# Rescheduling of the feed-forward phase: chunk loads, operand splits, bias adds, and output-weight fetches and splits spread over the chunk loop

A Trainium2 kernel in Tile, reviewed for correctness before it was run.

## The reference

~~~python
import numpy as np
import jax
import jax.numpy as jnp
def _softmax(x, axis=-1):
    return jax.nn.softmax(x, axis=axis)
def _gelu(x):
    return jax.nn.gelu(x, approximate=True)
def _silu(x):
    return jax.nn.silu(x)
def _sigmoid(x):
    return jax.nn.sigmoid(x)
def _layernorm(x, axis=-1, eps=1e-05):
    m = jnp.mean(x, axis=axis, keepdims=True)
    v = jnp.var(x, axis=axis, keepdims=True)
    return (x - m) / jnp.sqrt(v + eps)
def _scatter_add(tgt, idx, src, axis=0):
    return tgt.at[idx].add(src)
def _segment_sum(src, seg, n):
    return jax.ops.segment_sum(src, seg, n)
kernel_name = 'mk_gnn_preln_d1_gnn_r16_673c24'
def setup_inputs(seed: int=0):
    np.random.seed(seed)
    _w = jnp.asarray
    def _rec_inputs():
        import jax
        import jax.numpy as jnp
        _gk = jax.random.key(seed)
        x = 7.22e-05 + 1 * jax.random.normal(jax.random.fold_in(_gk, 1), (1024, 512), jnp.float32)
        src = jax.random.randint(jax.random.fold_in(_gk, 2), (16384,), 0, 1024, jnp.int32)
        dst = jax.random.randint(jax.random.fold_in(_gk, 3), (16384,), 0, 1024, jnp.int32)
        _o = jnp.argsort(dst, stable=True)
        src = src[_o]
        dst = dst[_o]
        return (x, src, dst)
    x, src, dst = _rec_inputs()
    def _L0_gnn_setup():
        import jax, jax.numpy as jnp
        import numpy as np
        N, D, BS, M, DC, H, DH, L, E = (1024, 512, 16, 256, 512, 8, 64, 4, 16384)
        EPS = 1e-05
        def _ln(x, w, b):
            mu = jnp.mean(x, -1, keepdims=True)
            var = jnp.var(x, -1, keepdims=True)
            return (x - mu) * jax.lax.rsqrt(var + EPS) * w + b
        def _gcn(x, src, dst, W, b, n):
            deg = jax.ops.segment_sum(jnp.ones_like(src, dtype=x.dtype), dst, num_segments=n)
            dinv = jnp.where(deg > 0, deg ** (-0.5), 0.0)
            norm = dinv[src] * dinv[dst]
            h = x @ W
            out = jax.ops.segment_sum(h[src] * norm[:, None], dst, num_segments=n)
            return out + b
        def _attn(xf, cond, Wq, Wk, Wv, Wo):
            n, d = xf.shape
            xb = xf.reshape(BS, n // BS, d)
            q = (xb @ Wq).reshape(BS, -1, H, DH)
            k = (cond @ Wk).reshape(BS, -1, H, DH)
            v = (cond @ Wv).reshape(BS, -1, H, DH)
            att = jnp.einsum('bnhd,bmhd->bhnm', q, k) * DH ** (-0.5)
            w = jax.nn.softmax(att, axis=-1)
            o = jnp.einsum('bhnm,bmhd->bnhd', w, v).reshape(BS, -1, H * DH)
            return (o @ Wo).reshape(n, d)
        key = jax.random.key(seed)
        ks = jax.random.split(key, 24)
        s = lambda fi, fo: (2.0 / (fi + fo)) ** 0.5
        inp = {'x': jax.random.normal(ks[0], (N, D), jnp.float32), 'edge_index': jax.random.randint(ks[1], (2, E), 0, N, jnp.int64), 'cond': jax.random.normal(ks[2], (BS, M, DC), jnp.float32), 'bn_w': jnp.ones((D,), jnp.float32), 'bn_b': jnp.zeros((D,), jnp.float32), 'gcn_in_w': jax.random.normal(ks[3], (D, D), jnp.float32) * s(D, D), 'gcn_in_b': jnp.zeros((D,), jnp.float32), 'gcn_out_w': jax.random.normal(ks[4], (D, D), jnp.float32) * s(D, D), 'gcn_out_b': jnp.zeros((D,), jnp.float32), 'Wq': jax.random.normal(ks[5], (L, D, H * DH), jnp.float32) * s(D, H * DH), 'Wk': jax.random.normal(ks[6], (L, DC, H * DH), jnp.float32) * s(DC, H * DH), 'Wv': jax.random.normal(ks[7], (L, DC, H * DH), jnp.float32) * s(DC, H * DH), 'Wo': jax.random.normal(ks[8], (L, H * DH, D), jnp.float32) * s(H * DH, D), 'ln2_w': jnp.ones((L, D), jnp.float32), 'ln2_b': jnp.zeros((L, D), jnp.float32), 'ln3_w': jnp.ones((L, D), jnp.float32), 'ln3_b': jnp.zeros((L, D), jnp.float32), 'geglu_w': jax.random.normal(ks[9], (L, D, 8 * D), jnp.float32) * s(D, 8 * D), 'geglu_b': jnp.zeros((L, 8 * D), jnp.float32), 'ffo_w': jax.random.normal(ks[10], (L, 4 * D, D), jnp.float32) * s(4 * D, D), 'ffo_b': jnp.zeros((L, D), jnp.float32)}
        return inp
    _L0_gnn_all = _L0_gnn_setup()
    _L0_gnn_in = {k: v for k, v in _L0_gnn_all.items() if k in ('cond', 'bn_w', 'bn_b', 'gcn_in_w', 'gcn_in_b', 'gcn_out_w', 'gcn_out_b', 'Wq', 'Wk', 'Wv', 'Wo', 'ln2_w', 'ln2_b', 'ln3_w', 'ln3_b', 'geglu_w', 'geglu_b', 'ffo_w', 'ffo_b')}
    del _L0_gnn_all
    return {'x': x, 'src': src, 'dst': dst, 'L0_gnn_cond': _L0_gnn_in['cond'], 'L0_gnn_bn_w': _L0_gnn_in['bn_w'], 'L0_gnn_bn_b': _L0_gnn_in['bn_b'], 'L0_gnn_gcn_in_w': _L0_gnn_in['gcn_in_w'], 'L0_gnn_gcn_in_b': _L0_gnn_in['gcn_in_b'], 'L0_gnn_gcn_out_w': _L0_gnn_in['gcn_out_w'], 'L0_gnn_gcn_out_b': _L0_gnn_in['gcn_out_b'], 'L0_gnn_Wq': _L0_gnn_in['Wq'], 'L0_gnn_Wk': _L0_gnn_in['Wk'], 'L0_gnn_Wv': _L0_gnn_in['Wv'], 'L0_gnn_Wo': _L0_gnn_in['Wo'], 'L0_gnn_ln2_w': _L0_gnn_in['ln2_w'], 'L0_gnn_ln2_b': _L0_gnn_in['ln2_b'], 'L0_gnn_ln3_w': _L0_gnn_in['ln3_w'], 'L0_gnn_ln3_b': _L0_gnn_in['ln3_b'], 'L0_gnn_geglu_w': _L0_gnn_in['geglu_w'], 'L0_gnn_geglu_b': _L0_gnn_in['geglu_b'], 'L0_gnn_ffo_w': _L0_gnn_in['ffo_w'], 'L0_gnn_ffo_b': _L0_gnn_in['ffo_b']}
def reference(x, src, dst, L0_gnn_cond, L0_gnn_bn_w, L0_gnn_bn_b, L0_gnn_gcn_in_w, L0_gnn_gcn_in_b, L0_gnn_gcn_out_w, L0_gnn_gcn_out_b, L0_gnn_Wq, L0_gnn_Wk, L0_gnn_Wv, L0_gnn_Wo, L0_gnn_ln2_w, L0_gnn_ln2_b, L0_gnn_ln3_w, L0_gnn_ln3_b, L0_gnn_geglu_w, L0_gnn_geglu_b, L0_gnn_ffo_w, L0_gnn_ffo_b):
    import jax
    import jax.numpy as jnp
    def _L0_gnn_ref(x, edge_index, cond, bn_w, bn_b, gcn_in_w, gcn_in_b, gcn_out_w, gcn_out_b, Wq, Wk, Wv, Wo, ln2_w, ln2_b, ln3_w, ln3_b, geglu_w, geglu_b, ffo_w, ffo_b):
        import jax, jax.numpy as jnp
        import numpy as np
        N, D, BS, M, DC, H, DH, L, E = (1024, 512, 16, 256, 512, 8, 64, 4, 16384)
        EPS = 1e-05
        def _ln(x, w, b):
            mu = jnp.mean(x, -1, keepdims=True)
            var = jnp.var(x, -1, keepdims=True)
            return (x - mu) * jax.lax.rsqrt(var + EPS) * w + b
        def _gcn(x, src, dst, W, b, n):
            deg = jax.ops.segment_sum(jnp.ones_like(src, dtype=x.dtype), dst, num_segments=n)
            dinv = jnp.where(deg > 0, deg ** (-0.5), 0.0)
            norm = dinv[src] * dinv[dst]
            h = x @ W
            out = jax.ops.segment_sum(h[src] * norm[:, None], dst, num_segments=n)
            return out + b
        def _attn(xf, cond, Wq, Wk, Wv, Wo):
            n, d = xf.shape
            xb = xf.reshape(BS, n // BS, d)
            q = (xb @ Wq).reshape(BS, -1, H, DH)
            k = (cond @ Wk).reshape(BS, -1, H, DH)
            v = (cond @ Wv).reshape(BS, -1, H, DH)
            att = jnp.einsum('bnhd,bmhd->bhnm', q, k) * DH ** (-0.5)
            w = jax.nn.softmax(att, axis=-1)
            o = jnp.einsum('bhnm,bmhd->bnhd', w, v).reshape(BS, -1, H * DH)
            return (o @ Wo).reshape(n, d)
        n = x.shape[0]
        loops = jnp.arange(n)
        src = jnp.concatenate([edge_index[0], loops])
        dst = jnp.concatenate([edge_index[1], loops])
        x_in = x
        mu = jnp.mean(x, 0)
        var = jnp.var(x, 0)
        h = (x - mu) * jax.lax.rsqrt(var + EPS) * bn_w + bn_b
        h = _gcn(h, src, dst, gcn_in_w, gcn_in_b, n)
        for i in range(L):
            a = _attn(_ln(h, ln2_w[i], ln2_b[i]), cond, Wq[i], Wk[i], Wv[i], Wo[i])
            h = h + a
            u = _ln(h, ln3_w[i], ln3_b[i]) @ geglu_w[i] + geglu_b[i]
            val, gate = jnp.split(u, 2, axis=-1)
            f = val * jax.nn.gelu(gate, approximate=False)
            h = h + f @ ffo_w[i] + ffo_b[i]
        h = _gcn(h, src, dst, gcn_out_w, gcn_out_b, n)
        return h + x_in
    edge_index = jnp.stack([src, dst])
    h = jnp.maximum(_layernorm(x, axis=-1), 0.0)
    x = x + _L0_gnn_ref(h, edge_index, L0_gnn_cond, L0_gnn_bn_w, L0_gnn_bn_b, L0_gnn_gcn_in_w, L0_gnn_gcn_in_b, L0_gnn_gcn_out_w, L0_gnn_gcn_out_b, L0_gnn_Wq, L0_gnn_Wk, L0_gnn_Wv, L0_gnn_Wo, L0_gnn_ln2_w, L0_gnn_ln2_b, L0_gnn_ln3_w, L0_gnn_ln3_b, L0_gnn_geglu_w, L0_gnn_geglu_b, L0_gnn_ffo_w, L0_gnn_ffo_b)
    return x
_drawn_inputs = setup_inputs
def setup_inputs(seed=0):
    import zlib
    import numpy as np
    out = dict(_drawn_inputs(seed))
    spreads = {'L0_gnn_bn_w': (1.0, 0.6),
     'L0_gnn_bn_b': (0.0, 0.1),
     'L0_gnn_gcn_in_b': (0.0, 0.1),
     'L0_gnn_gcn_out_b': (0.0, 0.1),
     'L0_gnn_ln2_w': (1.0, 0.6),
     'L0_gnn_ln2_b': (0.0, 0.8),
     'L0_gnn_ln3_w': (1.0, 0.584),
     'L0_gnn_ln3_b': (0.0, 0.406),
     'L0_gnn_geglu_b': (0.0, 0.1),
     'L0_gnn_ffo_b': (0.0, 0.1)}
    factors = {}
    for name, (base, spread) in spreads.items():
        noise = np.random.default_rng([zlib.crc32(name.encode()), seed]).standard_normal(out[name].shape)
        drawn = base * np.exp(spread * noise) if base else spread * noise
        out[name] = jnp.asarray(drawn.astype(out[name].dtype))
    for name, factor in factors.items():
        out[name] = (out[name] * factor).astype(out[name].dtype)
    return out
~~~

## The kernel before

This version passed the check below.

Parts that the change does not touch are left out, as marked.

~~~python
from contextlib import ExitStack, contextmanager, nullcontext
import concourse.bass as bass
import concourse.tile as tile
from concourse import mybir
from concourse.masks import make_identity
from concourse._compat import with_exitstack
F32 = mybir.dt.float32
F16 = mybir.dt.float16
BF16 = mybir.dt.bfloat16
F32R = mybir.dt.float32r
I32 = mybir.dt.int32
AF = mybir.ActivationFunctionType
OP = mybir.AluOpType
AX = mybir.AxisListType
P = 128
EPS = 1e-5
RSQRT_SEED = float(0x5F3759DF)
TINY = 2.0 ** -12
INWARD = 1.0 - 2.0 ** -13
@with_exitstack
def gnn_kernel(
    ctx: ExitStack,
# ... lines 23 to 46 left out
):
    nc = tc.nc
    pin = tc.keep_in_program_order
    N, D = x.shape
    E = src.shape[0]
    BS, M, DC = cond.shape
    L = Wq.shape[0]
    DFF = ffo_w.shape[1]
    H = 8
    DH = D // H
    NB = N // P
    KC = D // P
    HP = H // 2
    ET = E // P
    NPG = N // BS
    NG = NB
    R = DFF // D
    MB = M // P
    assert (D, DC, DH, NPG) == (512, 512, 64, 64) and M == 256
    const = ctx.enter_context(tc.tile_pool(name="const", bufs=1))
    slots = ctx.enter_context(tc.tile_pool(name="slots", bufs=36))
    work = ctx.enter_context(tc.tile_pool(name="work", bufs=10))
    hpool = ctx.enter_context(tc.tile_pool(name="hpool", bufs=1))
    rows = ctx.enter_context(tc.tile_pool(name="rows", bufs=1))
    small = ctx.enter_context(tc.tile_pool(name="small", bufs=4))
    dram = ctx.enter_context(tc.tile_pool(name="dram", bufs=1, space=bass.MemoryType.DRAM))
    psum = ctx.enter_context(tc.tile_pool(name="psum", bufs=8, space=bass.MemoryType.PSUM))
    @contextmanager
    def waiting_for(ins, engine):
# ... lines 76 to 78 left out
        for i in traced[n:]:
            if i.engine == engine:
                tc.add_manual_dep(i, ins.ins.name, mybir.DependencyInfo(
                    mybir.DependencyClass.Sync, mybir.DependencyReason.DATA))
    @contextmanager
    def in_order(engine):
        traced = nc.cur_bb.bb.instructions
        n = len(traced)
        before = next((i for i in reversed(traced) if i.engine == engine), None)
        yield
        for i in traced[n:]:
            if i.engine == engine:
                if before is not None:
                    tc.add_manual_dep(i, before.name, mybir.DependencyInfo(
                        mybir.DependencyClass.NoSync, mybir.DependencyReason.DATA))
                before = i
    def bank(name):
        return psum.tile([P, 512], F32, tag="bank", name=name)
    def t512(name, dtype=F32):
        return work.tile([P, 512], dtype, tag="t512", name=name)
    def slot(name):
        return slots.tile([P, 2, 512], F32, tag="slot", name=name)
# ... lines 101 to 109 left out
    def load_row(vec, offset, name, t=None):
        t = rows.tile([P, D], F32, tag="row", name=name) if t is None else t
# ... lines 112 to 117 left out
    def rsqrt(var, name, eps=0.0):
        k = var.shape[1]
        def t(n, dtype=F32):
            return small.tile([P, k], dtype, tag=f"rs_{n}{k}", name=f"{n}_{name}",
                              bufs=4 if k == 1 or n == "y" else 2)
        v = t("v")
        rsqrt.first = nc.vector.tensor_scalar(v, var, float(eps), None, OP.add)
# ... lines 125 to 135 left out
    def moments_into(mv, xts, name):
        for i, xt in enumerate(xts):
            st = small.tile([P, 6], F32, tag="st", name=f"st_{name}_{i}")
# ... lines 139 to 142 left out
    def moments(xts, name, kept=None):
        mv = kept
        if mv is None:
            n = len(xts)
            mv = small.tile([P, 2 * n], F32, tag=f"mv{n}", name=f"mv_{name}", bufs=2)
# ... lines 148 to 157 left out
    def normalised(xts, name):
        return scaled(xts, *moments(xts, name), name)
    def transposed(t, name, each=lambda ins: ins):
        pt = bank(f"tr_{name}")
        for k in range(4):
# ... lines 163 to 165 left out
    ident = const.tile([P, P], F32, name="ident")
    make_identity(nc, ident)
    ones = const.tile([P, 1], F32, name="ones")
    nc.vector.memset(ones, 1.0)
    cols = const.tile([P, 4 * L * KC + 2 * KC], F32, name="cols")
    gcols = const.tile([P, L * 2 * DFF // P], F32, name="gcols")
    dinv = const.tile([P, NB], F32, name="dinv")
    x_mean = const.tile([P, 2, NB], F32, name="x_mean")
    x_root, x_shift = (const.tile([P, NB], F32, name=n) for n in ("x_root", "x_shift"))
    c_dram = dram.tile([NB, P, NB, P], F32, name="c_dram")
    dinv_dram = dram.tile([NB, P], F32, name="dinv_dram")
    left_dram = dram.tile([NB, P, N], F32, name="left_dram")
    LN2W, LN2B, LN3W, LN3B = (i * L * KC for i in range(4))
    BNW = 4 * L * KC
    BNB = BNW + KC
    hall = hpool.tile([P, NB, D], F32, name="hall")
    h = [hall[:, nb, :] for nb in range(NB)]
    base_dram = dram.tile([NB, P, D], F32, name="base_dram")
    cond_dram = dram.tile([NG, P, 4 * 512], F32, name="cond_dram")
    f_dram = dram.tile([2, DFF // P, P, 2, 256], F32, name="f_dram")
# ... lines 186 to 195 left out
    def halves_of(t):
        return t.rearrange("p (a b) -> p a b", a=2)
    def turn_cond(g, by=(0, 1), each=lambda ins: ins):
        t = slots_of(2, f"ct_0_{g}")
        for i, ctile in enumerate(raw_conds.pop(g)):
# ... lines 201 to 227 left out
    def blocks_of_w(w):
        return [w[k][:, :, d * M:(d + 1) * M] for d in range(2) for k in range(2)]
    def multiply(to, left, right, cols_of, start, each=lambda ins: ins):
        for n, (l0, l1, r0, r1) in enumerate(cols_of):
            at = to if len(cols_of) == 1 else to[:, n * (r1 - r0):(n + 1) * (r1 - r0)]
# ... lines 233 to 317 left out
    def keys(l, g, wk, n=0, by=(0, 1)):
        to = blocks_in(kTs, g, f"kT_{l}_{g}")
        return [Twelve(f"k_{l}_{g}_{c}", wk, c, conds[g], to(c), by[c % 2]) for c in range(n, KC)]
    def values(l, g, wv, n=0, by=(0, 1)):
        to = blocks_in(vs, g, f"v_{l}_{g}")
        return [Twelve(f"v_{l}_{g}_{c}", conds[g], c, wv, to(c), by[c % 2])
# ... lines 324 to 326 left out
    gp = graph.enter_context(tc.tile_pool(name="graph", bufs=1))
    edges_i = gp.tile([ET, 2, P], I32, name="edges_i")
# ... lines 329 to 342 left out
    ids = gp.tile([P, N], F16, name="ids")
    tid = gp.tile([P, 1], I32, name="tid")
    nc.gpsimd.iota(tid, pattern=[[0, 1]], base=0, channel_multiplier=1)
    n_cols = cols.shape[1]
    prow = gp.tile([n_cols, P], F32, name="prow")
# ... lines 348 to 354 left out
    grow = gp.tile([P, P], F32, name="grow")
    nc.gpsimd.dma_start(grow, geglu_b.rearrange("l (c p) -> (l c) p", p=P))
    WIN = 48
    AHEAD = (WIN - N // ET) // 2
    first_of = [min(max(t * (N // ET) - AHEAD, 0), N - WIN) for t in range(ET)]
    edges_f = gp.tile([ET, 3, P], F32, name="edges_f")
    nc.vector.tensor_copy(edges_f[:, 2, :], edges_i[:, 1, :])
    first = gp.tile([P, 2], F32, name="first")
# ... lines 363 to 365 left out
    part_i = gp.tile([ET, 2, P], I32, name="part_i")
    nc.vector.tensor_scalar(part_i[:, 0, :], edges_i[:, 0, :], P - 1, None, OP.bitwise_and)
    nc.vector.tensor_scalar(part_i[:, 1, :], edges_i[:, 0, :], 7, None, OP.logical_shift_right)
    high = gp.tile([ET, P], F32, name="high")
# ... lines 370 to 374 left out
    ends = gp.tile([P, 2], F32, name="ends")
    nc.vector.tensor_reduce(ends[:, 0:1], edges_f[:, 2, :], AX.X, OP.min)
    nc.vector.tensor_reduce(ends[:, 1:2], edges_f[:, 2, :], AX.X, OP.max)
    outside = gp.tile([P, 2], F32, name="outside")
# ... lines 379 to 389 left out
    edges_t = gp.tile([P, 2, ET], F32, name="edges_t")
    nc.scalar.copy(edges_t, pe[:, :2 * P].rearrange("p (a b) -> p a b", a=2))
    low_t, key_t = edges_t[:, 0, :], edges_t[:, 1, :]
    minus_low = gp.tile([P, ET], F32, name="minus_low")
    nc.scalar.mul(minus_low, pe[:, :P], -1.0)
    n_out = gp.tile([1, 2], F32, name="n_out")
    nc.vector.tensor_copy(n_out, pout[:1, :2])
    total_out = gp.tile([1, 1], I32, name="total_out")
# ... lines 398 to 419 left out
    bmv = small.tile([P, KC, 2], F32, tag="bmv", name="bmv", bufs=1)
    bst = gp.tile([P, KC, 2, 6], F32, name="bst")
# ... lines 422 to 427 left out
    bscale, bmean, bshift = (small.tile([P, KC], F32, tag=f"{n}", name=f"{n}", bufs=1)
# ... lines 429 to 458 left out
    C = slots_of(NB, "c")
    counts = [by_sources(c.bitcast(F32R)) for c in C]
    ident_16 = gp.tile([P, P], BF16, name="ident_16")
# ... lines 462 to 465 left out
    HALF = P // 2
# ... lines 467 to 473 left out
    def low_hot(t, name):
        hot = gp.tile([P, P], BF16, tag="low", name=name, bufs=5)
        nc.vector.tensor_scalar(hot, ids[:, :P], low_t[:, t:t + 1], None, OP.is_equal)
        return hot
    def low_hots(t, n):
        off = gp.tile([P, n, P], BF16, tag="off", name=f"off_{t}", bufs=2)
# ... lines 480 to 487 left out
    def count(t):
# ... lines 489 to 491 left out
        hot = gp.tile([P, NB, WIN], BF16, tag="hot", name=f"hot_{t}", bufs=10)
# ... lines 493 to 516 left out
    def count_any():
# ... lines 518 to 525 left out
        for quarter in range(4):
            of = [bank(f"ca_{quarter}_{s}") for s in range(4)]
            n0 = quarter * 2 * P
            for t in range(ET):
                low = low_hot(t, f"la_{quarter}_{t}")
                for s in range(NB):
                    hot = gp.tile([P, 2 * P], BF16, tag="hot", name=f"ha_{quarter}_{t}_{s}",
# ... lines 533 to 605 left out
    root = rsqrt(pdeg[:, :NB], "deg")
    with waiting_for(rsqrt.first, mybir.EngineType.PE):
        begin("k1", 0, raw_wk, raw_x[0, 1])
    def of_twelve_bits(rows):
        return [t.bitcast(F32R) for t in rows]
    def aggregate(parts, name, emit):
        for ds in [(0, 1), *((d,) for d in range(2, NB))]:
            pa = [bank(f"agg_{name}_{d}") for d in ds]
# ... lines 614 to 619 left out
            for d, to in zip(ds, pa):
                emit(d, to)
    def aggregate_turned(pa, counts, parts, sources, half, stop):
        for k in range(KC):
            for s in sources:
# ... lines 625 to 642 left out
    parts_pool = graph.enter_context(tc.tile_pool(name="parts", bufs=NB))
    high_rows = [parts_pool.tile([P, 512], F32, tag="high", name=f"high_{nb}") for nb in range(NB)]
# ... lines 645 to 658 left out
    def acc_tile(name):
        return accs.tile([P, 512], F32, tag="acc", name=name)
    def turn(xn, to_halves, c0, wcol, bcol, name, by=(0, 1), each=lambda ins: ins):
        pt = transposed(xn, name, each)
        for k in range(KC):
# ... lines 664 to 676 left out
    def scores(l, g, qT, kT):
# ... lines 678 to 689 left out
        for u in range(4):
            ps3 = banks[u].rearrange("p (a m) -> p a m", a=2)
            nmax = small.tile([P, 2], F32, tag="nmax", name=f"nmax_{l}_{g}_{u}")
# ... lines 693 to 695 left out
            tot = small.tile([P, 2], F32, tag="tot", name=f"tot_{l}_{g}_{u}")
# ... lines 697 to 699 left out
            inv = small.tile([P, 2], F32, tag="inv", name=f"inv_{l}_{g}_{u}")
# ... lines 701 to 706 left out
    def mix(l, g, probs, v, hooks, each=pin):
# ... lines 708 to 723 left out
        for c2 in range(2):
            pTs = []
            for j in range(2):
# ... lines 727 to 729 left out
                if j:
                    nc.vector.tensor_copy(pT, pt)
                else:
                    nc.scalar.copy(pT, pt)
                pTs.append(pT)
# ... lines 735 to 747 left out
    def wo_sums(wo):
# ... lines 749 to 751 left out
        for to, of, less in ((t1, b12, b11), (t3, b22, b12), (t2, b22, t1), (t4, b21, t2)):
            nc.gpsimd.tensor_tensor(to, of, less, OP.subtract)
        return [b11, b21, b22, t4, t1, t2, t3]
    def pair_sums(l, g, oTs):
        n = f"{l}_{g}"
        t = nc.gpsimd
        a11, a12, a21, a22 = (halves_of(oT[:, k * M:(k + 1) * M]) for oT in oTs for k in range(2))
        s, more = acc_tile(f"os_{n}"), acc_tile(f"om_{n}")
# ... lines 760 to 764 left out
        return [a11, a12, s4, a22, s1, s2, a21], more[:, M:], acc_tile(f"ou_{n}")
    def attn_out_pair(g, left, p1, kept, right, ab, cd, each=lambda ins: ins):
        t = nc.gpsimd
        a, b, c, d = ab[:, :M], ab[:, M:], cd[:, :M], cd[:, M:]
        h11, h12, h21, h22 = (h[g + i][:, j * M:(j + 1) * M] for i in range(2) for j in range(2))
# ... lines 770 to 776 left out
        yield
        product(5, b, False)
        nc.vector.tensor_tensor(u2, b, p1, OP.add)
        t.tensor_tensor(p7, p7, u2, OP.add)
        product(4, d, False)
        nc.vector.tensor_tensor(h22, d, h22, OP.add)
        t.tensor_tensor(h22, p7, h22, OP.add)
        yield
        product(1, a, False)
        nc.vector.tensor_tensor(h11, a, h11, OP.add)
        product(3, c, False)
        nc.vector.tensor_tensor(h21, c, h21, OP.add)
        t.tensor_tensor(h21, u2, h21, OP.add)
        yield
        product(2, d, False)
        nc.vector.tensor_tensor(h12, d, h12, OP.add)
        t.tensor_tensor(h12, u2, h12, OP.add)
# ... lines 794 to 798 left out
    def geglu_weights(l, r, wval, wgate):
        s = slots_of(3, f"ges_{l}_{r}")
        sums_of_a(nc.gpsimd, *wval, *wgate, *s)
        return order7([*wval, *wgate], *s)
    def out_weights(t, l, r, wff):
# ... lines 804 to 808 left out
    class Quad:
        def __init__(self, l, r, c, left, right, f):
            self.n, self.c, self.f = f"{l}_{r}_{c}", c, f
            self.cv = l * 2 * DFF // P + r * KC + c
            self.left, self.right = left, right
        def product(self, i, to, start, each=lambda ins: ins):
            multiply(to, self.left[i], self.right[i],
                     [(self.c * P, (self.c + 1) * P, 0, 512)], start, each)
# ... lines 817 to 821 left out
        def second(self):
            self.product(1, self.a, False)
        def gate(self, pre, name):
            cg = self.cv + DFF // P
            nc.scalar.activation(pre, pre, AF.Gelu, bias=gcols[:, cg:cg + 1])
        def rest(self, fill):
            n, bias = self.n, gcols[:, self.cv:self.cv + 1]
            b, c, d = (bank(f"{x}_{n}") for x in ("gb", "gc", "gd"))
# ... lines 830 to 835 left out
            add(u2, b, self.s1)
            fill()
            self.product(6, c, True, pin)
            add(u3, c, u2)
            fill()
            self.product(4, d, True, pin)
            add(g1, d, u3)
            self.gate(g1, n)
            fill()
            self.product(3, c, False, pin)
            add(g0, c, u2)
            self.gate(g0, n)
            fill()
            self.product(2, d, False, pin)
            add(d, d, u2)
            pin(nc.vector.scalar_tensor_tensor(f0, self.a, bias, g0, OP.add, OP.mult))
            pin(nc.vector.scalar_tensor_tensor(f1, d, bias, g1, OP.add, OP.mult))
            self.f.store(self.c)
            fill()
    SPLIT = (0, 5, 6, 4, 1, 3)
    def begin_right(name, x, h, s):
        nc.scalar.mul(h.bitcast(F32R), x, INWARD / TINY)
        for k in range(2):
            more = t512(f"{name}_{k}")
            nc.scalar.mul(more, h[:, k, :], 1.0 + TINY)
            yield
            pin(nc.vector.scalar_tensor_tensor(s.bitcast(F32R)[:, k, :], x[:, k, :], 1.0 / TINY,
                                               more, OP.mult, OP.subtract))
    def finish_right(name, x, h):
        low = slot(name)
        for k in range(2):
            yield low
            pin(nc.vector.scalar_tensor_tensor(low.bitcast(F32R)[:, k, :], x[:, k, :], 1.0 / TINY,
                                               h[:, k, :], OP.mult, OP.subtract))
    def split_left(x, h, l, s):
        pin(nc.scalar.mul(h.bitcast(F32R), x, INWARD * TINY))
        pin(nc.vector.scalar_tensor_tensor(l.bitcast(F32R), h, -1.0 / TINY, x, OP.mult, OP.add))
        for at in range(0, x.shape[-1], 512):
            h_at, l_at, s_at = (t[:, at:at + 512] for t in (h, l, s.bitcast(F32R)))
            pin(nc.gpsimd.tensor_tensor(s_at, h_at, l_at, OP.subtract))
    def columns_of(t):
        return t.rearrange("p (b k c) -> p b k c", k=2, c=P)
    def flat(t):
        return t.rearrange("p a b -> p (a b)")
    class Chunk:
        def __init__(self, l, r, c):
            self.n, self.c = f"{l}_{r}_{c}", c
            self.cv = l * 2 * DFF // P + r * KC + c
            self.x = [flat(slot(f"gxa_{self.n}")), t512(f"gxb_{self.n}")]
            if c % 2 == 0:
                tag = ("row", "last")[c // 2]
                Chunk.room = rows.tile([P, D], F32, tag=tag, name=f"gy_{self.n}")
            self.last = columns_of(Chunk.room)[:, c % 2]
            for k, n in enumerate((2, 1)):
                for j in range(2):
                    c0 = j * DFF + r * D + c * P
                    of = geglu_w[l][2 * k * P:2 * (k + 1) * P, c0:c0 + P]
                    nc.sync.dma_start(columns_of(self.x[k])[:, n * j],
                                      of.rearrange("(k p) f -> p k f", p=P))
            self.parts = [None, None]
        def sums(self):
            a, b = (columns_of(x) for x in self.x)
            for to, x, y, op in ((a[:, 3], a[:, 2], b[:, 1], OP.add),
                                 (a[:, 2], a[:, 0], a[:, 2], OP.subtract),
                                 (a[:, 1], a[:, 3], a[:, 0], OP.subtract),
                                 (self.last, b[:, 0], a[:, 1], OP.subtract)):
                pin(nc.gpsimd.tensor_tensor(to, x, y, op))
        def split(self, low):
            if low:
                to = [t512(f"g{n}b_{self.n}") for n in "hls"]
            else:
                to = [flat(slot(f"g{n}a_{self.n}")) for n in "hls"]
            split_left(self.x[low], *to)
            self.parts[low] = [columns_of(t.bitcast(F32R)) for t in to]
        def part(self, i, which):
            n = SPLIT.index(i)
            return self.parts[n // 4][which][:, n % 4]
        def multiply(self, i, which, to, start, stop):
            for k in range(2):
                pin(nc.tensor.matmul(to, self.part(i, which)[:, k, :],
                                     self.rights[i][which].bitcast(F32R)[:, k, :],
                                     start=start and k == 0, stop=stop and k == 1,
                                     skip_group_check=True))
        def begin(self, i):
            to = self.banks[i] = bank(f"g{i}_{self.n}")
            self.multiply(i, 0, to, True, False)
            self.multiply(i, 1, to, False, True)
            return to
        def scale(self, i):
            to = self.begin(i)
            pin(nc.scalar.mul(to, to, 1.0 + TINY))
# ... lines 927 to 929 left out
        def end(self, i):
            to = self.banks[i]
            self.multiply(i, 2, to, False, True)
            return to
        def gate(self, to, of):
            cg = self.cv + DFF // P
            pin(nc.scalar.activation(to, of, AF.Gelu, bias=gcols[:, cg:cg + 1]))
        def steps(self, sum_next):
            n, bias = self.n, gcols[:, self.cv:self.cv + 1]
            def add(to, x, y):
# ... lines 940 to 964 left out
            for k in range(2):
                pin(nc.tensor.matmul(d, self.last[:, k, :], self.rights[2][:, k, :], start=False,
                                     stop=k == 1, skip_group_check=True))
            f0, f1 = self.f.of(self.c)
# ... lines 969 to 987 left out
    UNITS = DFF // (2 * P)
    class Output:
        def __init__(self, l):
            self.l, self.raw, self.f, self.raw_w, self.w, self.banks = l, {}, {}, {}, {}, {}
        def fetch(self, n):
            if n < 2 * UNITS:
                s, u = divmod(n, UNITS)
                self.raw[n] = slot(f"fr_{self.l}_{n}")
                nc.sync.dma_start(self.raw[n], f_dram[s, 2 * u:2 * u + 2].rearrange(
                    "c p i n -> p c (i n)"))
        def split(self, n):
            if n in self.raw:
                self.f[n] = left_parts([self.raw.pop(n)], f"f_{self.l}_{n}", nc.vector)
        def fetch_w(self, u):
            if u < UNITS:
                self.raw_w[u] = slot(f"wff_{self.l}_{u}")
                nc.sync.dma_start(self.raw_w[u], ffo_w[self.l][2 * u * P:2 * (u + 1) * P, :].rearrange(
                    "(k p) f -> p k f", p=P))
        def split_w(self, u):
            x, name = self.raw_w.pop(u), f"wff_{self.l}_{u}"
            h, l, s = self.w[u] = [slot(f"{n}_{name}") for n in ("bh", "bl", "bs")]
            nc.scalar.mul(twelve_bits(h), x, INWARD / TINY)
            yield
            for k in range(2):
# ... lines 1012 to 1017 left out
                yield
        def ahead(self):
            for u in range(UNITS):
                yield from self.split_w(u)
        def unit(self, n):
            s, u = divmod(n, UNITS)
            left, right = self.f.pop(n), self.w[u]
            for b in range(4):
                if u == 0:
# ... lines 1027 to 1041 left out
    class QueryQuad:
# ... lines 1043 to 1053 left out
        def second(self):
            self.product(1, self.a, False)
            nc.scalar.copy(self.to[0][0], self.a)
        def rest(self):
            def add(to, of, term):
                nc.vector.tensor_tensor(to, of, term, OP.add)
# ... lines 1060 to 1090 left out
    mv_first = [small.tile([P, 2 * 4], F32, tag="mv_first", name=f"mv_first_{i}", bufs=2)
# ... lines 1092 to 1102 left out
    def scaled_by_act(blocks, mv, root, name):
        n = len(blocks)
        less = small.tile([P, 4], F32, tag="less", name=f"less_{name}", bufs=2)[:, :n]
# ... lines 1106 to 1115 left out
    def take_moments(l, blocks, start=0, stop=None):
        n, name = len(blocks), f"{l}_{blocks[0]}"
        stop = stop or n
        if not start:
            mv_ready[blocks[0]] = small.tile([P, 2 * n], F32, tag=f"mv{n}", name=f"mv_{name}", bufs=2)
# ... lines 1121 to 1137 left out
    accs = ctx.enter_context(tc.tile_pool(name="accs", bufs=6))
    wos = ctx.enter_context(tc.tile_pool(name="wos", bufs=1))
    def four_wide(name):
        return wos.tile([P, 4, 512], F32, tag="wos", name=name)
# ... lines 1142 to 1179 left out
    for l in range(L):
        lnS = []
        if l:
            units = keys(l, 0, wk, by=(0, 0)) + values(l, 0, wv, by=(0, 0))
            units[0].to()
            with waiting_for(right_parts.last, mybir.EngineType.Pool):
                wq = weight_sums(wq, f"wqs_{l}")
        else:
            scale_first(1, deviations(mv_first[1], "ln2_0_4"))
            with waiting_for(scale_first.last, mybir.EngineType.Pool):
                wq = weight_sums(wq, "wqs_0")
            kTs[0], vs[0], kTs[1] = (begun[n] for n in ("k0", "v0", "k1"))
# ... lines 1192 to 1242 left out
        def ln3_norm(*blocks, behind=None):
            with tc.issue_after(behind.ins) if behind else nullcontext():
                if blocks:
                    of = [h[nb] for nb in blocks]
                    name = f"ln3_{l}_{blocks[0]}"
                    xns.update(zip(blocks, scaled(of, *moments(of, name), name)))
        def ln3_turn(nb, by=(0, 1), each=lambda ins: ins):
            turn(xns.pop(nb), ln3T[nb // 4], nb % 4 * P, LN3W + l * KC, LN3B + l * KC,
                 f"ln3_{l}_{nb}", by, each)
        def ln3_sums(t, nb):
            c0 = nb % 4 * P
            of = [ln3T[i][k][:, :, c0:c0 + P] for k in range(2) for i in range(2)]
            return sums_of_b(t, *of, *(x[:, :, c0:c0 + P] for x in ln3S), nc.gpsimd)
        def add_bias(nb):
            return nc.gpsimd.tensor_tensor(h[nb], h[nb], ffb, OP.add)
        if l == 0:
            nc.vector.tensor_tensor(x_shift, x_mean.rearrange(
# ... lines 1260 to 1266 left out
        def base_of(nb):
            (xt, bias_out), xn = fetched.pop(nb), acc_tile(f"again_{nb}")
            nc.scalar.activation(xn, xt, AF.Relu, bias=x_shift[:, nb:nb + 1],
                                 scale=x_root[:, nb:nb + 1])
# ... lines 1271 to 1277 left out
        def nothing():
            pass
        oTs, ends = [], []
        for g in range(NG - 1):
            if g == NG - 2:
                take_ln3()
                raw = load_geglu(l, 0)
            probs = scores(l, g, qT, kTs.pop(g))
            for end in ends:
                end()
            if g == NG - 2:
                with waiting_for(scores.last, mybir.EngineType.Pool):
                    left = geglu_weights(l, 0, *raw)
            if not g:
                with waiting_for(scores.last, mybir.EngineType.Pool):
                    wo7 = wo_sums(wo)
            if g in (1, 2):
                fetch_x(2 * l + g - 1)
            k = keys(l, g + 1, wk, 1 if l == 0 and g == 0 else 0)
            for i, u in enumerate(k):
                u.begin()
                if i > 1:
                    k[i - 2].end()
            k[-2].end()
            v = values(l, g + 1, wv)
            oTs.append(mix(l, g, probs, vs.pop(g), (k[-1].end, nothing, v[0].begin)))
            if g == NG - 2:
                ln3_norm(g - 2, g - 1, behind=mix.last)
# ... lines 1306 to 1309 left out
            if g % 2:
                blocks = pair_sums(l, g - 1, oTs)
                oTs.clear()
            with tc.issue_after(pair_sums.last.ins) if g % 2 else nullcontext():
                split_cond(l, g + 2)
            if l:
# ... lines 1316 to 1320 left out
            if g % 2:
                pair = attn_out_pair(g - 1, *blocks, wo7, bank(f"oab_{l}_{g}"), bank(f"ocd_{l}_{g}"),
                                     pin)
                next(pair)
                if g > 1:
                    moments_into(mv_kept[:, 2 * (g - 3):2 * (g - 1)], [h[g - 3], h[g - 2]],
# ... lines 1327 to 1331 left out
            if g % 2:
                next(pair)
            v[2].end()
            ends = [v[3].end]
            if g % 2:
                next(pair)
                ends.insert(0, lambda pair=pair: next(pair, None))
                if g == NG - 3:
                    scale_kept()
            if g == NG - 2:
                for nb in range(4, 6):
                    ln3_turn(nb, each=pin)
                for nb in (g - 2, g - 1):
                    ln3_sums(nc.gpsimd, nb)
            if l == 0 and g + 3 < NG:
                turn_cond(g + 3, each=pin)
        oT, = oTs
        g = NG - 1
        f, quads = quads_of(l, 0, left, right)
        probs = scores(l, g, qT, kTs.pop(g))
        for end in ends:
            end()
        attn_out(l, g - 1, oT, wo)
        quads[0].first()
        quads[1].first()
        oT = mix(l, g, probs, vs.pop(g), (nothing, quads[2].first, nothing), lambda ins: ins)
        ln3_norm(g - 1)
        attn_out(l, g, oT, wo)
        xns[g], = normalised([h[g]], f"ln3_{l}_{g}")
        quads[3].first()
        quads[0].second()
        ln3_turn(g - 1, (0, 0))
        ln3_sums(nc.vector, g - 1)
        quads[1].second()
        ln3_turn(g, (1, 1))
        summed = ln3_sums(nc.vector, g)
        with tc.issue_after(summed.ins):
            for nb in range(NB):
                add_bias(nb)
        quads[2].second()
        quads[3].second()
        last = l == L - 1
        lnT = None
        more = [slot(f"gr_{l}_{i}") for i in range(2 * len(SPLIT) - 2)]
        wide = four_wide(f"gr_{l}")
        more.extend(wide[:, 2 * i:2 * i + 2, :] for i in range(2))
        begun = {i: (right[i], *more[2 * n:2 * n + 2]) for n, i in enumerate(SPLIT)}
        Chunk.rights = {2: right[2]}
        def finish_rights(*of):
            for i in of:
                x, high, mid = begun[i]
                flow = finish_right(f"gl_{l}_{i}", x, high)
                Chunk.rights[i] = high, next(flow), mid
                yield
                for _ in flow:
                    yield
        def all_parts():
            for i in SPLIT:
                yield from begin_right(f"gt_{l}_{i}", *begun[i])
                yield from finish_rights(i)
        parts = all_parts()
        next(parts)
        def fill():
            next(parts, None)
        chunks = [(r, c) for r in range(1, R) for c in range(KC)]
        ready = []
        def load():
            if chunks:
                ready.append(Chunk(l, *chunks.pop(0)))
        def sum_chunk(n):
            if n < len(ready):
                ready[n].sums()
        def split(n, low):
            if n < len(ready):
                ready[n].split(low)
        for c, q in enumerate(quads):
            q.rest(fill)
            if c == 1:
                load()
                sum_chunk(0)
            if c == 2:
                split(0, False)
                split(0, True)
        for _ in parts:
            pass
        load()
        sum_chunk(1)
        output = Output(l)
        ahead = output.ahead()
        fetches = [(R - 2, 0), (R - 2, 3), (R - 1, 1), (R - 1, 3)]
        splits = {(R - 2, 1): 3, (R - 2, 2): 2, (R - 1, 0): 3, (R - 1, 1): 2}
        before = None
        for r in range(1, R):
            f = Gated(l, r)
            for c in range(KC):
                if (r, c) in fetches:
                    output.fetch_w(fetches.index((r, c)))
                if (r, c) == (R - 1, KC - 2):
                    output.fetch(0)
                chunk = ready.pop(0)
                flow = chunk.steps(lambda: sum_chunk(1))
                chunk.f = f
                next(flow)
                split(0, False)
                load()
                for step in range(3):
                    if before:
                        next(before, None)
                    next(flow)
                    if step < splits.get((r, c), 0):
                        next(ahead)
                split(0, True)
                before = flow
        output.split(0)
        output.fetch(1)
        for _ in range(3):
            next(before, None)
        def nothing():
            pass
        beside = {}
        if last:
            hs_out.extend(RowsInTurn(f"hs_{n}_out") for n in ("high", "low"))
            def begin_last():
                for nb in (0, 1, 4, 5):
                    into_parts(nb)
            def fetch_counts():
                nonlocal again, dinv_row
                again, dinv_row = load_counts()
            def fetch_last():
                nonlocal w_out
                w_out = out_weights(nc.gpsimd, L, 0, load_w(gcn_out_w, "w_out"))
            beside = {8: begin_last, 9: fetch_counts, 13: fetch_last}
        else:
            half = [0, 1, 4, 5], [2, 3, 6, 7]
            wk, wv = [[], [], []], [[], [], []]
            def fetch_next():
                nonlocal raw_wk
                raw_wk = load_w(Wk[l + 1], f"wk_{l + 1}")
                load_cond(l + 1, 0)
            def fetch_values():
                nonlocal raw_wv
                raw_wv = load_w(Wv[l + 1], f"wv_{l + 1}")
            def split_of(to, raw, name, i):
                for part, t in zip(to, right_parts(raw[i:i + 1], f"{name}_{l + 1}_{i}")):
                    part.extend(t)
            def norm_first():
                take_moments(l + 1, half[0], 2)
                ready_first(l + 1, half[0])
            def fetch_more():
                nonlocal wq, ffb
                wq = load_w(Wq[l + 1], f"wq_{l + 1}")
                ffb = load_row(ffo_b, (l + 1) * D, f"ffb_{l + 1}")
                load_cond(l + 1, 1)
            beside = {8: lambda: (fetch_next(), take_moments(l + 1, half[0], 0, 2)),
                      9: lambda: split_of(wk, raw_wk, "wk", 0),
                      10: lambda: split_of(wk, raw_wk, "wk", 1),
                      11: lambda: (norm_first(), fetch_values()),
                      12: lambda: split_cond(l + 1, 0),
                      13: lambda: split_of(wv, raw_wv, "wv", 0),
                      14: fetch_more}
        with in_order(mybir.EngineType.DVE):
            for n in range(2 * UNITS):
                output.fetch(n + 2)
                output.split(n + 1)
                output.fetch_w(n + 4)
                for _ in range(5):
                    next(ahead, None)
                output.unit(n)
                beside.get(n, nothing)()
            if not last:
                split_of(wv, raw_wv, "wv", 1)
    for nb in (6, 7, 2, 3):
        into_parts(nb)
    parts_out = [{nb: of.bitcast(F32R) for nb, of in rows.items()} for rows in hs_out]
    base = load_base()
    pas = []
    for half in range(2):
        pas.append([bank(f"agg_out_{half}_{k}") for k in range(KC)])
        for _ in aggregate_turned(pas[half], again, parts_out, (0, 1, 4, 5), half, False):
            pass
    aT = [slots_of(2, f"aT_{half}") for half in range(2)]
    with tc.If(unsorted > 0):
        add_left_turned(slot("left_out"), hs_out, pas)
    (a11, a12), (a21, a22) = aT
# ... lines 1516 to 1522 left out
    for k in aggregate_turned(pas[1], again, parts_out, (6, 7, 2, 3), 1, True):
        scale(1, k)
        sum_up(*((s3, a11, a21, OP.subtract) if k < 2 else (s1, a21, a22, OP.add)), k % 2)
    for sums in (s2, s1, a11), (s4, a12, s2):
        for i in range(2):
            sum_up(*sums, OP.subtract, i)
    class Rows:
# ... lines 1530 to 1546 left out
        def second(self):
            self.product(1, self.x[:, :M], False)
        def shared(self):
            self.y = bank(f"py_{self.p}")
# ... lines 1551 to 1553 left out
            for row, j in ((1, 1), (1, 0), (0, 1)):
                self.add(row, slice(j * M, (j + 1) * M), u2, nc.gpsimd)
        def third(self):
            self.product(6, self.y[:, :M], False)
            self.add(1, slice(M, D), self.y[:, :M])
        def fourth(self):
            self.product(4, self.x[:, M:], False)
            self.add(1, slice(M, D), self.x[:, M:])
        def lower(self):
            self.product(3, self.y[:, :M], False)
            self.add(1, slice(0, M), self.y[:, :M])
            self.store(1)
        def upper(self):
            self.product(2, self.x[:, M:], False)
            self.add(0, slice(0, D), self.x)
            self.store(0)
# ... lines 1570 to 1574 left out
    for two in every[:2], every[2:]:
        for step in Rows.shared, Rows.third, Rows.fourth, Rows.lower, Rows.upper:
            for x in two:
                step(x)
_INS = [
    "x", "src", "dst", "L0_gnn_cond", "L0_gnn_bn_w", "L0_gnn_bn_b",
# ... lines 1581 to 1585 left out
def kernel(**inputs):
    import numpy as _np
    import concourse.bacc as _bacc
    import concourse.tile as _tile
    from concourse import mybir as _mybir
    from concourse.bass_utils import run_bass_kernel_spmd as _run
    nc = _bacc.Bacc("TRN2", target_bir_lowering=False, num_devices=1)
    arrays, args = {}, []
    for name in _INS:
        a = _np.ascontiguousarray(inputs[name])
        arrays[f"in_{name}_dram"] = a
        args.append(
            nc.dram_tensor(
# ... lines 1599 to 1602 left out
    args.append(
        nc.dram_tensor("out_0_dram", shape, _mybir.dt.float32, kind="ExternalOutput").ap()
    )
    with _tile.TileContext(nc) as tc:
        gnn_kernel(tc, *args)
    r = _run(nc, [arrays], core_ids=[0])
    return r.results[0]["out_0_dram"]
~~~

## The change

The change evens out the load on the Pool and Vector engines in the feed-forward part of each layer. The eight `add_bias` instructions no longer sit in one block before the quads; one follows the operand sums in each of the first eight calls of `sum_and_bias`. The first chunk is loaded one quad earlier and split on the Vector engine during the last quad. The output-weight fetches and splits advance at a regular pace of about one step per chunk.

~~~diff
--- before.py
+++ after.py
@@ -1,5 +1,6 @@
 from contextlib import ExitStack, contextmanager, nullcontext
+from itertools import islice
 import concourse.bass as bass
 import concourse.tile as tile
 from concourse import mybir
 from concourse.masks import make_identity
@@ -851,8 +852,9 @@
             pin(nc.vector.scalar_tensor_tensor(f0, self.a, bias, g0, OP.add, OP.mult))
             pin(nc.vector.scalar_tensor_tensor(f1, d, bias, g1, OP.add, OP.mult))
             self.f.store(self.c)
             fill()
+            fill()
     SPLIT = (0, 5, 6, 4, 1, 3)
     def begin_right(name, x, h, s):
         nc.scalar.mul(h.bitcast(F32R), x, INWARD / TINY)
         for k in range(2):
@@ -866,14 +868,14 @@
         for k in range(2):
             yield low
             pin(nc.vector.scalar_tensor_tensor(low.bitcast(F32R)[:, k, :], x[:, k, :], 1.0 / TINY,
                                                h[:, k, :], OP.mult, OP.subtract))
-    def split_left(x, h, l, s):
+    def split_left(x, h, l, s, t):
         pin(nc.scalar.mul(h.bitcast(F32R), x, INWARD * TINY))
         pin(nc.vector.scalar_tensor_tensor(l.bitcast(F32R), h, -1.0 / TINY, x, OP.mult, OP.add))
         for at in range(0, x.shape[-1], 512):
             h_at, l_at, s_at = (t[:, at:at + 512] for t in (h, l, s.bitcast(F32R)))
-            pin(nc.gpsimd.tensor_tensor(s_at, h_at, l_at, OP.subtract))
+            pin(t.tensor_tensor(s_at, h_at, l_at, OP.subtract))
     def columns_of(t):
         return t.rearrange("p (b k c) -> p b k c", k=2, c=P)
     def flat(t):
         return t.rearrange("p a b -> p (a b)")
@@ -899,14 +901,14 @@
                                  (a[:, 2], a[:, 0], a[:, 2], OP.subtract),
                                  (a[:, 1], a[:, 3], a[:, 0], OP.subtract),
                                  (self.last, b[:, 0], a[:, 1], OP.subtract)):
                 pin(nc.gpsimd.tensor_tensor(to, x, y, op))
-        def split(self, low):
+        def split(self, low, t):
             if low:
                 to = [t512(f"g{n}b_{self.n}") for n in "hls"]
             else:
                 to = [flat(slot(f"g{n}a_{self.n}")) for n in "hls"]
-            split_left(self.x[low], *to)
+            split_left(self.x[low], *to, t)
             self.parts[low] = [columns_of(t.bitcast(F32R)) for t in to]
         def part(self, i, which):
             n = SPLIT.index(i)
             return self.parts[n // 4][which][:, n % 4]
@@ -1363,12 +1365,9 @@
         ln3_turn(g - 1, (0, 0))
         ln3_sums(nc.vector, g - 1)
         quads[1].second()
         ln3_turn(g, (1, 1))
-        summed = ln3_sums(nc.vector, g)
-        with tc.issue_after(summed.ins):
-            for nb in range(NB):
-                add_bias(nb)
+        ln3_sums(nc.vector, g)
         quads[2].second()
         quads[3].second()
         last = l == L - 1
         lnT = None
@@ -1400,51 +1399,63 @@
                 ready.append(Chunk(l, *chunks.pop(0)))
         def sum_chunk(n):
             if n < len(ready):
                 ready[n].sums()
-        def split(n, low):
+        def split(n, low, t=nc.gpsimd):
             if n < len(ready):
-                ready[n].split(low)
+                ready[n].split(low, t)
+        first_chunk = [lambda: split(0, False, nc.vector), lambda: split(0, True, nc.vector)]
         for c, q in enumerate(quads):
-            q.rest(fill)
+            q.rest((lambda: first_chunk.pop(0)() if first_chunk else fill()) if c == KC - 1 else fill)
+            if c == 0:
+                load()
             if c == 1:
-                load()
                 sum_chunk(0)
             if c == 2:
-                split(0, False)
-                split(0, True)
-        for _ in parts:
-            pass
-        load()
+                load()
         sum_chunk(1)
+        biased = iter(range(NB))
+        def sum_and_bias():
+            sum_chunk(1)
+            for nb in islice(biased, 1):
+                pin(add_bias(nb))
         output = Output(l)
         ahead = output.ahead()
-        fetches = [(R - 2, 0), (R - 2, 3), (R - 1, 1), (R - 1, 3)]
-        splits = {(R - 2, 1): 3, (R - 2, 2): 2, (R - 1, 0): 3, (R - 1, 1): 2}
         before = None
         for r in range(1, R):
             f = Gated(l, r)
             for c in range(KC):
-                if (r, c) in fetches:
-                    output.fetch_w(fetches.index((r, c)))
+                n = (r - R + 2) * KC + c
+                if n % KC == KC - 1:
+                    output.fetch_w(n // KC + 1)
                 if (r, c) == (R - 1, KC - 2):
                     output.fetch(0)
                 chunk = ready.pop(0)
-                flow = chunk.steps(lambda: sum_chunk(1))
+                flow = chunk.steps(sum_and_bias)
                 chunk.f = f
                 next(flow)
-                split(0, False)
-                load()
+                if before:
+                    split(0, False)
+                    load()
+                for _ in parts:
+                    pass
+                if (r, c) == (R - 1, KC - 1):
+                    output.split(0)
+                    output.fetch(1)
                 for step in range(3):
                     if before:
                         next(before, None)
                     next(flow)
-                    if step < splits.get((r, c), 0):
+                    if step == 0 and n >= 0 and n % KC == 0:
                         next(ahead)
+                    if step == 1 and not before:
+                        split(0, False)
+                        load()
                 split(0, True)
+                if n >= 0:
+                    next(ahead)
                 before = flow
-        output.split(0)
-        output.fetch(1)
+        output.fetch_w(3)
         for _ in range(3):
             next(before, None)
         def nothing():
             pass
@@ -1486,10 +1497,10 @@
                       9: lambda: split_of(wk, raw_wk, "wk", 0),
                       10: lambda: split_of(wk, raw_wk, "wk", 1),
                       11: lambda: (norm_first(), fetch_values()),
                       12: lambda: split_cond(l + 1, 0),
-                      13: lambda: split_of(wv, raw_wv, "wv", 0),
-                      14: fetch_more}
+                      13: fetch_more,
+                      14: lambda: split_of(wv, raw_wv, "wv", 0)}
         with in_order(mybir.EngineType.DVE):
             for n in range(2 * UNITS):
                 output.fetch(n + 2)
                 output.split(n + 1)
~~~

## The check

The check is the build for the chip, then a run in the instruction-level simulator with its race detector on. The run must end, and the outputs must be finite and agree with the reference within bounds. The ways it can end:

A. it passes
B. a data race: two accesses to the same memory (SBUF, PSUM or DRAM) that nothing orders, a PSUM bank conflict among them
C. a semaphore race: a wait that different increments can meet, or an increment or clear that is not ordered with a wait and can change what the wait sees
D. deadlock or hang: instructions wait on each other for ever, whether the build finds the cycle, the simulator stops, or the run times out
E. NaN or inf turns up in an output or on the way
F. wrong values: finite, but they differ from the reference by more than the check allows
G. a read of memory that was never written or still holds another tile's data, or an access out of bounds
H. the build refuses the kernel: no space, an operand or instruction that the hardware rules do not allow, or a check of the builder such as low-precision accumulation
I. the chip stops the program with an error

## The review, before the run

**Row slot shared by `ffb` and the chunk rooms (least trust).**
- The pool is `rows = ... tile_pool(name="rows", bufs=1)`. `load_row` allocates `rows.tile([P, D], F32, tag="row", ...)`. `fetch_more` sets `ffb = load_row(ffo_b, (l + 1) * D, ...)` without passing `t`, so `ffb` occupies the only "row" slot.
- `Chunk.__init__` takes `tag = ("row", "last")[c // 2]` for even `c`. Room `gy_{l}_1_0` therefore wants the same slot, as do the rooms of (2,0) and (3,0).
- Before the change, all eight `add_bias(nb)` were traced ahead of the quads' `rest`. The last reader of `ffb` therefore preceded the first write of any room.
- After the change, chunk (1,0) is created at `c == 0`, and `sum_chunk(0)` at `c == 1` writes `self.last`, the room's first write. The first `add_bias` is traced only when a flow calls `sum_and_bias`. With one per call, the eighth comes no earlier than the eighth chunk.
- The room's write needs `ffb` released. The release needs `add_bias(0..7)`.
- Both sides are pinned on Pool: `pin(nc.gpsimd.tensor_tensor(to, x, y, op))` in `sums` and `pin(add_bias(nb))`. The scheduler cannot hoist the bias adds over the sums.
- This is a cycle: sum of chunk (1,0) → slot → `ffb` release → `add_bias` → pinned behind that sum. No visible line gives "row" a second buffer or moves `ffb`. If layer 0 loads its bias elsewhere, layer 1 still meets the cycle, because `fetch_more` is visible.

**Bias values.** If `sum_next` runs once per chunk, there are 3 × 4 = 12 calls for 8 blocks, so `islice(biased, 1)` covers all of them before `output.unit`. The adds commute with the output adds. The LN3 reads of `h` come earlier in the code, so the dependencies hold.

**Output weights.** `n` runs from -4 to 7.
- `fetch_w` gets 0 at n = -1, 1 at n = 3 and 2 at n = 7, and `fetch_w(3)` follows the loop. The later loop starts at `fetch_w(4)`, so nothing is missed.
- Steps of `ahead` number 8 at chunk ends plus 2 at n = 0 and 4, which is 10 as before. If `split_w` has five yields, as the `range(5)` loop suggests, unit 0 ends at n = 3 and unit 1 starts at n = 4, after its fetch.

**First trip of the chunk loop.** `load()` moves to `step == 1` when `before` is None. If `sum_next` ran in the first step, `sum_chunk(1)` would find one entry and skip chunk (1,2). The body of `steps` is not fully visible, so a small risk remains.

**Rights.** `for _ in parts: pass` now runs after the first `next(flow)`. An entry missing from `Chunk.rights` would be a Python error. The added `fill()` per quad advances the generator further beforehand.

**Split on the Vector engine.** `t` is shadowed only inside a generator expression and a list comprehension, each with its own scope. The subtraction has the same operands and F32R output on either engine, so numerics are unchanged. Vector accepts SBUF operands in this form.

**f_dram.** `fetch(0)` and `fetch(1)` read chunks 0 to 3 of r = 0, stored by the quads earlier. `output.split(0)` follows `fetch(0)` by one chunk.

**Slots and work tiles.** "slot" has 36 buffers and "t512" has 10. The first chunk's split is later and the second load earlier. Swapping entries 13 and 14 of `beside` changes the order of "slot" users. The exact peak cannot be counted from the visible lines; an overflow here would also be a wait cycle.

**PSUM.** Bank requests and matmul flags are unchanged. Tile adds the semaphores and orders same-bank accesses.

Chances: A 13, B 1, C 1, D 78, E 1, F 2, G 2, H 2, I 0.

Forecast: D

## The result

The version deadlocked.

~~~text
DeadlockException: Deadlock detected!
Tile gy_0_1_0_18202 (needed by I-18254, InstTensorTensor from kernel.py::904) is waiting for a slot of tag 'row' of pool 'rows' (bufs=1); all of that tag's slots are held by ffb_0_15282.
If the tiles on a line above must be live at the same time, raise bufs= for their tag or give some of them another tag.
  line 1617, in kernel: with _tile.TileContext(nc) as tc:
~~~

## The repair

A later version passed the same check. Against the failing version:

~~~diff
--- before.py
+++ after.py
@@ -1168,19 +1168,18 @@
                                        OP.subtract)
     class RowsInTurn(dict):
         def __init__(self, name):
             self.name = name
         def take(self, nb):
             pair = slot(f"{self.name}_{nb // 2}")
             for i in range(2):
                 self[nb // 2 * 2 + i] = pair[:, i, :]
     wq = load_w(Wq[0], "wq_0")
-    ffb = load_row(ffo_b, 0, "ffb_0")
     with tc.issue_after(load_w.last.ins):
         for d in range(NB):
             nc.sync.dma_start(c_dram[:, :, d, :].rearrange("s p n -> p s n"), by_sources(C[d]))
     again = dinv_row = w_out = raw_wv = None
     for l in range(L):
         lnS = []
         if l:
             units = keys(l, 0, wk, by=(0, 0)) + values(l, 0, wv, by=(0, 0))
             units[0].to()
@@ -1249,20 +1248,18 @@
                     name = f"ln3_{l}_{blocks[0]}"
                     xns.update(zip(blocks, scaled(of, *moments(of, name), name)))
         def ln3_turn(nb, by=(0, 1), each=lambda ins: ins):
             turn(xns.pop(nb), ln3T[nb // 4], nb % 4 * P, LN3W + l * KC, LN3B + l * KC,
                  f"ln3_{l}_{nb}", by, each)
         def ln3_sums(t, nb):
             c0 = nb % 4 * P
             of = [ln3T[i][k][:, :, c0:c0 + P] for k in range(2) for i in range(2)]
             return sums_of_b(t, *of, *(x[:, :, c0:c0 + P] for x in ln3S), nc.gpsimd)
-        def add_bias(nb):
-            return nc.gpsimd.tensor_tensor(h[nb], h[nb], ffb, OP.add)
         if l == 0:
             nc.vector.tensor_tensor(x_shift, x_mean.rearrange(
                 "p a (b c) -> p (a b) c", c=2)[:, :, 0], x_root, OP.mult)
             nc.vector.tensor_scalar(x_shift, x_shift, -1.0, None, OP.mult)
         fetched = {}
         def fetch_x(nb):
             fetched[nb] = acc_tile(f"x_again_{nb}"), acc_tile(f"bias_out_{nb}")
             nc.sync.dma_start(fetched[nb][0], x[nb * P:(nb + 1) * P, :])
             load_row(gcn_out_b, 0, "bias_out", fetched[nb][1])
@@ -1408,22 +1405,23 @@
             q.rest((lambda: first_chunk.pop(0)() if first_chunk else fill()) if c == KC - 1 else fill)
             if c == 0:
                 load()
             if c == 1:
                 sum_chunk(0)
             if c == 2:
                 load()
         sum_chunk(1)
         biased = iter(range(NB))
+        ffb = []
         def sum_and_bias():
             sum_chunk(1)
-            for nb in islice(biased, 1):
-                pin(add_bias(nb))
+            for nb in islice(biased, 1) if ffb else ():
+                pin(nc.gpsimd.tensor_tensor(h[nb], h[nb], ffb[0], OP.add))
         output = Output(l)
         ahead = output.ahead()
         before = None
         for r in range(1, R):
             f = Gated(l, r)
             for c in range(KC):
                 n = (r - R + 2) * KC + c
                 if n % KC == KC - 1:
                     output.fetch_w(n // KC + 1)
@@ -1447,18 +1445,20 @@
                     next(flow)
                     if step == 0 and n >= 0 and n % KC == 0:
                         next(ahead)
                     if step == 1 and not before:
                         split(0, False)
                         load()
                 split(0, True)
                 if n >= 0:
                     next(ahead)
+                if not before:
+                    ffb.append(load_row(ffo_b, l * D, f"ffb_{l}", t512(f"ffb_{l}")))
                 before = flow
         output.fetch_w(3)
         for _ in range(3):
             next(before, None)
         def nothing():
             pass
         beside = {}
         if last:
             hs_out.extend(RowsInTurn(f"hs_{n}_out") for n in ("high", "low"))
@@ -1483,21 +1483,20 @@
                 nonlocal raw_wv
                 raw_wv = load_w(Wv[l + 1], f"wv_{l + 1}")
             def split_of(to, raw, name, i):
                 for part, t in zip(to, right_parts(raw[i:i + 1], f"{name}_{l + 1}_{i}")):
                     part.extend(t)
             def norm_first():
                 take_moments(l + 1, half[0], 2)
                 ready_first(l + 1, half[0])
             def fetch_more():
-                nonlocal wq, ffb
+                nonlocal wq
                 wq = load_w(Wq[l + 1], f"wq_{l + 1}")
-                ffb = load_row(ffo_b, (l + 1) * D, f"ffb_{l + 1}")
                 load_cond(l + 1, 1)
             beside = {8: lambda: (fetch_next(), take_moments(l + 1, half[0], 0, 2)),
                       9: lambda: split_of(wk, raw_wk, "wk", 0),
                       10: lambda: split_of(wk, raw_wk, "wk", 1),
                       11: lambda: (norm_first(), fetch_values()),
                       12: lambda: split_cond(l + 1, 0),
                       13: fetch_more,
                       14: lambda: split_of(wv, raw_wv, "wv", 0)}
         with in_order(mybir.EngineType.DVE):
~~~

## Which parts matter

Each of these was run through the same check:

- only the part of the repair at lines 1417 to 1420 (from `def sum_and_bias():`) of the failing version: gave wrong values ("output 0 (1024, 512): relative error 1.360e-01 (under 2e-2 is asked for); farthest at (500, 379): -0.18682444095611572 for -1.2171269655227661")
- only the part of the repair at lines 1492 to 1494 (from `nonlocal wq, ffb`) of the failing version: deadlocked, as before
- the repair without its part at lines 1177 to 1177 (from `ffb = load_row(ffo_b, 0, "ffb_0")`) of the failing version: passed the check
- the repair without its part at lines 1258 to 1259 (from `def add_bias(nb):`) of the failing version: passed the check
- the repair without its part at lines 1456 to 1456 (from `before = flow`) of the failing version: gave wrong values ("output 0 (1024, 512): relative error 1.360e-01 (under 2e-2 is asked for); farthest at (500, 379): -0.18682444095611572 for -1.2171269655227661")
- the repair without its part at lines 1492 to 1494 (from `nonlocal wq, ffb`) of the failing version: passed the check

## Why

**The slot.** The pool is opened as `tc.tile_pool(name="rows", bufs=1)`. `load_row` without a tile argument makes `rows.tile([P, D], F32, tag="row", name=name)`. `Chunk.__init__` takes the same tag for `c // 2 == 0` through `tag = ("row", "last")[c // 2]`. So the feed-forward bias and the room of chunk (1,0) share one slot.

**Code order.**
1. The holder comes first. `ffb = load_row(ffo_b, 0, "ffb_0")`, which the repair shows ahead of `for l in range(L):`, writes `ffb_0`.
2. The waiter comes next. `load()` after quad 0 creates chunk (1,0), and `sum_chunk(0)` after quad 1 traces its `sums`. The fourth tuple there targets `self.last`, which is the first write of `gy_0_1_0`.
3. The readers of `ffb_0` come last. `pin(add_bias(nb))` sits in `sum_and_bias`, which only `chunk.steps` receives, so every call lies in the later chunk loop. `islice(biased, 1)` yields one block per call, so eight calls are needed.

**The cycle.** The write of `gy_0_1_0` waits for `ffb_0` to release the slot. The release waits for all eight bias adds. Those are Pool instructions under `pin`, traced after the sums, which are also Pool instructions under `pin`. The adds therefore wait for the write. The message names the two ends: `gy_0_1_0_18202`, needed by the InstTensorTensor from the `sums` line, and `ffb_0_15282` holding the tag.

Before the change, the eight adds were traced under `issue_after(summed.ins)`, ahead of the first `q.rest`. `ffb_0` could then be released before any room was written.

**What the repair does.** Two parts do the work.
- The part at `def sum_and_bias():` makes the adds read `ffb[0]`, from a list that starts empty in each layer. No bias add after a room's first write then reads a "row" tile. Run alone, it no longer deadlocked, but gave wrong values (relative error 1.360e-01): nothing fills the list, so no bias is added.
- The part at `before = flow` fills the list after the first chunk, with a bias row in a `t512` tile of pool `work` (10 slots). The repair without it gave the same error.

Together, by reading, they are the cure: the long-lived bias leaves the one-slot tag and still reaches `h`. Calls made while the list is empty take nothing from `biased`, so no block is lost.

The other three parts are clean-up. The repair passed without each of them in turn: the removed `ffb_0` load, the removed `add_bias`, and the edit of `fetch_more`. A leftover load into "row" did no harm in those runs, where no bias add reads it. Changing `fetch_more` alone still deadlocked, since layer 0 does not take its own bias from it. Keeping only the two needed parts together is not run.

**Not settled.** No run removes the pins, so whether Tile would otherwise have moved the adds ahead is not shown. Layer 1 was not reached; the old `fetch_more` puts its bias in the same tag, so the same cycle is expected there. A tag of its own for `ffb`, or `bufs=2` for "row", is not run, and the space for it is not shown.

## On a chip

Nothing reaches a chip: the exception comes out of `with _tile.TileContext(nc) as tc:`, while the kernel is being built. If the same waits were written by hand, Pool would stop at the room's write, since its queue is strict FIFO and the adds that free the slot stand behind it. The Trainium skill's "Debugging Trainium Hangs" lists an unsatisfiable set of dependencies or semaphore waits as a cause of hangs.

## The review in hindsight

The review forecast D and named the same slot, holder and waiter as the tool. The deciding step was to treat the move of `add_bias` as a longer lifetime for `ffb`, and then ask what else uses its slot: "The room's write needs `ffb` released. The release needs `add_bias(0..7)`." It joined three places far apart: `bufs=1` on `rows`, the default tag in `load_row`, and the tag choice in `Chunk.__init__`. It then closed the loop with the two pins on Pool, where a weaker reading would have trusted the scheduler to move the adds forward.

It hedged over where layer 0 loads its bias, on a line that was left out; the repair shows that load is the plain `load_row` call. Its doubts about slot peaks, `Chunk.rights` and the first trip of the loop did not come true: the repaired version keeps that schedule and passes. No real flaw is left in the argument.

## What to carry to other kernels

When a change moves the last read of a tile later, list every other tile of the same tag and find the first write of each in code order. With `bufs=1`, a first write that now comes before the holder's last read closes a cycle if both are kept in program order on one engine. Check also that a fix which ends the deadlock still does the moved work: here one half of the repair built and ran, but gave wrong values because the bias was never added.
